# A change to a kernel

A Trainium2 kernel in raw Bass. Each change is traced through the code before it is run; then its result is given, and at the end why.

## The inputs

From the reference program:

~~~python
kernel_name = 'mk_flamingo_gated_d2_seqx_r4_f5c8e8'
~~~

The reference program's inputs, by name, type and shape:

~~~text
x: float32 [4, 512, 256]
ctx_1024: float32 [4, 512, 256]
mask_BxS2_bk1: bool [4, 512]
mask_SxS2_fk1: float32 [512, 512]
g_xattn: float32 [2]
g_ffn: float32 [2]
L0_xattn_relative_bias: float32 [1, 16, 512, 512]
L0_xattn_Wq: float32 [256, 256]
L0_xattn_bq: float32 [256]
L0_xattn_Wk: float32 [256, 256]
L0_xattn_bk: float32 [256]
L0_xattn_Wv: float32 [256, 256]
L0_xattn_bv: float32 [256]
L0_xattn_Wo: float32 [256, 256]
L0_xattn_bo: float32 [256]
L0_ffn_Wp1: float32 [256, 128]
L0_ffn_bp1: float32 [128]
L0_ffn_Wp2: float32 [128, 8]
L0_ffn_bp2: float32 [8]
L0_ffn_W1: float32 [8, 256, 512]
L0_ffn_b1: float32 [8, 512]
L0_ffn_W2: float32 [8, 512, 256]
L0_ffn_b2: float32 [8, 256]
L0_ffn_Wo: float32 [256, 256]
L0_ffn_bo: float32 [256]
L1_xattn_Wq: float32 [256, 256]
L1_xattn_bq: float32 [256]
L1_xattn_Wk: float32 [256, 256]
L1_xattn_bk: float32 [256]
L1_xattn_Wv: float32 [256, 256]
L1_xattn_bv: float32 [256]
L1_xattn_Wo: float32 [256, 256]
L1_xattn_bo: float32 [256]
L1_ffn_gate_w: float32 [8, 256]
L1_ffn_experts_gate_up: float32 [8, 704, 256]
L1_ffn_experts_down: float32 [8, 256, 352]
L1_ffn_shared_gate_w: float32 [704, 256]
L1_ffn_shared_up_w: float32 [704, 256]
L1_ffn_shared_down_w: float32 [256, 704]
L1_ffn_shared_expert_gate_w: float32 [1, 256]
~~~

## The kernel

This version passes the check below. Parts that the changes do not touch are left out, as marked.

~~~python
from contextlib import ExitStack
import concourse.bass as bass
from concourse import mybir
ALU = mybir.AluOpType
ACT = mybir.ActivationFunctionType
F32 = mybir.dt.float32
BF16 = mybir.dt.bfloat16
U32 = mybir.dt.uint32
U8 = mybir.dt.uint8
I32 = mybir.dt.int32
P = 128
HP = P // 2
B, S, D = 4, 512, 256
H, DH = 16, 16
N = B * S
DC = D // P
TT = N // P
QT = S // P
E0, F0, NAV = 8, 512, 128
E1, I1, SI = 8, 352, 704
# ... lines 21 to 26 stand in the diff
RUNS = [(0, 3), (3, 2), (5, 1)]
KS = DH * 6
PARTS = 8
STORED = 48 * (4 * B // PARTS)
EARLY = 1
SLOT_TILES = -(-(2 * TT + E1 - 1) // 4) * 4
USED_TILES = 2 * TT + E1 - 1
LAST_STEP = USED_TILES - (SLOT_TILES - 4)
def chunks(n):
    return [(a, min(P, n - a)) for a in range(0, n, P)]
def load_context(eng, w, a, layer, ld):
# ... lines 38 to 40 left out
    for b in range(B):
        eng.dma_start(w.cT[:, :, b * S:(b + 1) * S],
                      a["ctxT"].rearrange("(c p) n -> p c n", p=P)[:, :, b * S:(b + 1) * S]).then_inc(ld.ctx[b], 16)
# ... lines 44 to 64 left out
def load_bias(eng, at, bias_dram, hg, j):
    src = bias_dram.rearrange("(g j) (t p) k -> g j p t k", j=HG, p=P)
    eng.dma_start(at.bias[:, j, :, :], src[bass.ds(hg, 1), j, :, :, :].rearrange("g p t k -> (g p) t k")
                  ).then_inc(at.bias_loaded[j], 16)
def load_qk(eng, at, dram, per_head_bias, hg, b):
    for start, count in RUNS:
        rows = slice(start * DH, (start + count) * DH)
        for which, dst, first in ((0, at.qs, 3 - count), (1, at.ks, 0)):
            src = dram.qk[which, :, first:first + count, :, b * S:(b + 1) * S].rearrange(
                "(g j) s d t -> g (s d) j t", j=HG)
            eng.dma_start(dst[rows, b % 2, :, :], src[bass.ds(hg, 1)].rearrange("g p j t -> (g p) j t")
                          ).then_inc(at.qk_loaded[b % 2], 16)
    if per_head_bias:
        eng.dma_start(at.ks[KS:KS + 1, b % 2, :, :],
                      dram.keymask[b:b + 1, :].unsqueeze(1).to_broadcast([1, HG, S])
                      ).then_inc(at.qk_loaded[b % 2], 16)
def projection_phase(nc, sem, sb, w, at, a, dram, layer, ld, tag):
# ... lines 82 to 98 left out
    def part_rows(n, part):
        which, mo, b = place(n)
        return dram.qk[which, mo * H // 2:(mo + 1) * H // 2, part if which else 2 - part, :, b * S:(b + 1) * S]
    with nc.Block() as block:
        @block.sync
        def _(sp):
            if layer == 0:
                load_rest(sp, sb, w, at, a, layer, ld)
                sp.wait_ge(mask_kept, 1)
                sp.dma_start(dram.keymask, w.mf[:, :]).then_inc(mask_stored, 16)
            for n in range(NT):
                if n == NK + B:
# ... lines 111 to 114 left out
                    load_qk(sp, at, dram, layer == 0, 0, 0)
# ... lines 116 to 121 left out
        def _(pool):
            if layer == 0:
                nc.gpsimd.memset(sb.ident[:, :], 0.0).then_inc(consts, 1)
                pool.wait_ge(consts, 1)
                nc.gpsimd.affine_select(out=sb.ident[:, :], in_=sb.ident[:, :], compare_op=ALU.not_equal, fill=1.0,
                                        base=0, pattern=[[-1, P]], channel_multiplier=1).then_inc(consts, 1)
# ... lines 128 to 130 left out
            else:
                pool.nop().then_inc(consts, 3)
# ... lines 133 to 143 left out
        def _(pe):
# ... lines 145 to 156 left out
            def turn(g):
# ... lines 158 to 161 left out
                for c in range(DC):
                    for i in range(QT):
# ... lines 164 to 166 left out
                        last = nc.tensor.transpose(sb.ps[:, 4 + 2 * (g % 2) + c, i * P:(i + 1) * P],
                                                   sb.tok[:, t, c * P:(c + 1) * P], sb.ident[:, :])
                last.then_inc(turned, 1)
            def project(n):
# ... lines 171 to 178 left out
                for c in range(DC):
                    last = nc.tensor.matmul(sb.ps[:, n % 4, :], w.qk[:, which, c, mo * P:(mo + 1) * P],
                                            src[:, c, b * S:(b + 1) * S], start=(c == 0), stop=(c == DC - 1))
# ... lines 182 to 200 left out
        def _(act):
# ... lines 202 to 216 left out
            def keep_x(g):
                act.wait_ge(turned, g + 1)
                nc.scalar.activation(sb.xT[:, :, g * S:(g + 1) * S],
# ... lines 220 to 224 left out
            nc.scalar.activation(sb.std[:, :], sb.rstd[:, :], ACT.Sqrt).then_inc(std_ready, 1)
# ... lines 226 to 237 left out
        def _(dve):
# ... lines 239 to 249 left out
            def keep_v(v):
                dve.wait_ge(v_done, v + 1)
                nc.vector.tensor_tensor(
                    sb.v[:, 2 * v:2 * v + 2, :], sb.ps[:, 4 + v % 4, :].rearrange("p (a d) -> p a d", a=2),
                    w.bv[:, :].unsqueeze(1).to_broadcast([P, 2, D]), ALU.add).then_inc(v_copied, 1)
            def statistics(b):
                if layer == 0:
                    dve.wait_ge(ld.x[b], 16)
                for t in range(QT * b, QT * b + QT):
# ... lines 259 to 265 stand in the diff
                if b >= late:
                    cut_parts(b - late)
                statistics(b)
            for n in range(B - late, 4):
                cut_parts(n)
            for t in range(TT):
                dve.wait_ge(stats_done, t + 1)
                nc.vector.bn_aggr(sb.mv[:, t, :], sb.stats[:, t, :]).then_inc(mv_done, 1)
            dve.wait_ge(mv_done, TT)
            nc.vector.tensor_scalar(sb.rstd[:, :], sb.mv[:, :, 1], EPS, None, ALU.add).then_inc(var_ready, 1)
            if layer == 0:
                dve.wait_ge(ld.mask, 16)
                nc.vector.tensor_scalar(w.mf[:, :], w.m8[:, :].bitcast(U8), 1.0, -NEG, ALU.subtract, ALU.mult).then_inc(mask_kept, 1)
                dve.wait_ge(gates_ready, 1)
                nc.vector.tensor_scalar(sb.gate03[:, :], sb.gates[:, 2:3], 0.3, None, ALU.mult)
            dve.wait_ge(ld.q, 32)
            nc.vector.tensor_scalar(w.bqk[:, 0, :], w.bqk[:, 0, :], SCALE, None, ALU.mult).then_inc(q_scaled, 1)
            nc.vector.tensor_scalar(w.qk[:, 0, :, :], w.qk[:, 0, :, :], SCALE, None, ALU.mult).then_inc(q_scaled, 1)
            dve.wait_ge(std_ready, 1)
            nc.vector.reciprocal(sb.rstd[:, :], sb.std[:, :]).then_inc(rstd_ready, 1)
# ... lines 286 to 300 left out
            if layer == 1:
                dve.wait_ge(ld.mask, 16)
                nc.vector.tensor_scalar(at.bias[:, 0, :, :], at.bias[:, 0, :, :], MASK_C, None, ALU.mult)
            dve.wait_ge(ld.o, 32)
            nc.vector.tensor_scalar(w.bo[:, :], w.bo[:, :], sb.gates[:, layer:layer + 1], None, ALU.mult)
            for v in range(NV // 2, NV):
                keep_v(v)
def attention_phase(nc, sem, sb, at, dram, bias_dram, zeroed, tag):
# ... lines 309 to 325 left out
    zeros_ready = sem(tag + "zeros_ready")
    GROUPS = H // HG
    M = HG * B
    def groups(eng, body):
        for hg in range(GROUPS):
            body(hg, hg == 0, hg == GROUPS - 1)
# ... lines 332 to 334 left out
    for u in range(GROUPS * M * QT):
# ... lines 336 to 339 left out
    ring += [(out_done, GROUPS * B - 1 + 1), (out_done, GROUPS * B + 1)]
# ... lines 341 to 344 left out
    def slot(b, j):
        return j + HG * (b % 2) if j < HG - 1 else j
    with nc.Block() as block:
        @block.sync
        def _(sp):
            def body(hg, first, last):
                for j in range(2, HG) if first and per_head_bias else ():
                    load_bias(sp, at, bias_dram, 0, j)
                for i in range(PARTS) if first else ():
                    sp.wait_ge(at.stored[i], STORED)
                for b in range(1, B):
                    sp.wait_ge(scores_done, (hg * 4 + b) * 16 + 16)
                    load_qk(sp, at, dram, per_head_bias, hg, b)
                if not last:
                    sp.wait_ge(scores_done, (hg * 4 + 4) * 16 + 16)
                    load_qk(sp, at, dram, per_head_bias, hg + 1, 0)
                    for j in range(HG if per_head_bias else 0):
                        sp.wait_ge(biased, hg * 64 + 4 * (M - HG + j) + 4 + 2)
                        load_bias(sp, at, bias_dram, hg + 1, j)
            groups(sp, body)
        @block.tensor
        def _(pe):
            pe.nop().then_inc(scores_done, 32)
            def scores(hg, m, qts):
                b, j = m % M // HG, m % HG
                for qt in qts:
                    if j == 0 and qt == 0:
                        pe.wait_ge(qk_loaded[b % 2], (hg * 2 + (m // HG) // 2 + 1) * (16 * LOADS))
# ... lines 373 to 391 left out
            def values(hg, b, kt):
                pe.wait_ge(exp1 if kt >= 2 else exp0, hg * M + HG * b + HG + 1)
# ... lines 394 to 396 left out
                for j in range(HG):
                    pair = at.pT[:, slot(b, j), kt // 2 * 2:kt // 2 * 2 + 2, :].rearrange(
# ... lines 399 to 413 left out
            def body(hg, first, last):
                for m in range(M):
                    b, j = m // HG, m % HG
                    ahead = not (last and m + 2 >= M)
                    if not (first and b == 0):
                        values(*before(hg, b), j)
                    if ahead:
                        scores(hg, m + 2, (0, 1))
                    if j == 0 and not (first and b < 2):
                        turn_out(*before(*before(hg, b)))
                    turn(hg, m)
                    if ahead:
                        scores(hg, m + 2, (2, 3))
                if last:
                    turn_out(hg, B - 2)
                    for kt in range(QT):
                        values(hg, B - 1, kt)
                    turn_out(hg, B - 1)
            groups(pe, body)
        @block.vector
        def _(dve):
            dve.nop().then_inc(biased, 2)
            dve.nop().then_inc(out_done, 1)
            def add_bias(hg, m, qts):
                b, j = m % M // HG, m % HG
# ... lines 439 to 449 left out
            def turned_out(hg, b):
                return sb.ps[:, ring_bank(out_place[hg * B + b]), :].rearrange("p (t j w) -> p t j w", t=QT, j=HG)
            def invert_sums(hg, b):
                dve.wait_ge(out_turned, hg * B + b + 2)
                dve.wait_ge(out_done, hg * B + b + 1)
# ... lines 455 to 461 stand in the diff
                    ALU.mult).then_inc(out_done, 1)
            add_bias(0, 0, range(QT))
            add_bias(0, 1, range(QT))
            def body(hg, first, last):
                for m in range(M):
                    b, j = m // HG, m % HG
                    ahead = not (last and m + 2 >= M)
                    if ahead:
                        add_bias(hg, m + 2, (0, 1))
                    if j == 0 and not (first and b < 2):
                        invert_sums(*before(*before(hg, b)))
                        normalise(*before(*before(hg, b)))
                    if ahead:
                        add_bias(hg, m + 2, (2, 3))
                if last:
                    invert_sums(hg, B - 2)
                    normalise(hg, B - 2)
                    invert_sums(hg, B - 1)
                    normalise(hg, B - 1)
            groups(dve, body)
        @block.scalar
        def _(act):
            act.nop().then_inc(exp0, 1)
            act.nop().then_inc(exp1, 1)
            act.nop().then_inc(out_kept, 1)
# ... lines 487 to 494 left out
            def exps(hg, m, half, done):
                act.wait_ge(turned, (hg * M + m) * 2 + half + 1 + 8)
                nc.scalar.activation(at.pT[:, slot(m // HG, m % HG), 2 * half:2 * half + 2, :],
# ... lines 498 to 504 left out
            def body(hg, first, last):
                for m in range(M):
                    b, j = m // HG, m % HG
                    if j == 3 and not (first and b == 0):
                        keep_out(*before(hg, b))
                    exps(hg, m, 0, exp0)
                    exps(hg, m, 1, exp1)
                    if not (last and m + 2 >= M):
                        subtract_max(hg, m + 2, (0,))
                if last:
                    keep_out(hg, B - 1)
            groups(act, body)
        @block.gpsimd
        def _(pool):
            pool.nop().then_inc(turned, 8)
            pool.nop().then_inc(av_done, 2)
# ... lines 521 to 527 stand in the diff
                    s = at.s[m % 4][:, qt, :]
                    nc.gpsimd.tensor_tensor(s, at.nmax[:, m % 4, qt:qt + 1].to_broadcast([P, S]), s,
                                            ALU.subtract).then_inc(pool_less_max, 1)
            def keep_values(hg, b):
                pool.wait_ge(av_done, hg * B + b + 1)
                src = sb.v[:, b * QT:(b + 1) * QT, :].rearrange("p t (g f) -> p g t f", g=GROUPS)
                nc.gpsimd.tensor_copy(
                    at.vq[:, b % 2, :, :, 0:DH],
                    src[:, bass.ds(hg, 1), :, :].rearrange("p g t (j d) -> p (g t) j d", j=HG)).then_inc(v_ready, 1)
            subtract_max(0, 0, (1, 2, 3))
            subtract_max(0, 1, (1, 2, 3))
# ... lines 539 to 545 stand in the diff
                        keep_values(hg, m // HG)
                    if not (last and m + 2 >= M):
                        subtract_max(hg, m + 2, (1, 2, 3))
            groups(pool, body)
def output_phase(nc, sem, sb, w, tag, load, f, m):
# ... lines 551 to 557 left out
    def tile_of(buf, g):
        return buf.rearrange("p (b q) d -> p b q d", q=QT)[:, :, QT - 1 - g, :]
    def turned_tile_of(g):
        return sb.xT[:, :, :].rearrange("p c (b q s) -> p c b q s", b=B, q=QT)[:, :, :, QT - 1 - g, :]
    with nc.Block() as block:
# ... lines 563 to 566 left out
        def _(pe):
            def turn(g, bank):
                for c in range(DC):
                    for b in range(B):
                        last = nc.tensor.transpose(sb.ps[:, bank + c, b * P:(b + 1) * P],
                                                   tile_of(sb.tok, g)[:, b, c * P:(c + 1) * P], sb.ident[:, :])
# ... lines 573 to 584 left out
            def project(g):
                pe.wait_ge(tok_kept, g + 1)
                for v in range(2):
                    if g >= 2:
                        pe.wait_ge(added, 2 * (g - 2) + v + 1)
                    for i in range(2):
                        for c in range(DC):
                            last = nc.tensor.matmul(sb.ps[:, 4 + 2 * (g % 2) + v, i * D:(i + 1) * D],
# ... lines 593 to 640 left out
        def _(pool):
            for g in range(QT):
                xs = tile_of(sb.x, g)
                nc.gpsimd.tensor_tensor(xs, xs, w.bo[:, :].unsqueeze(1).to_broadcast([P, B, D]),
                                        ALU.add).then_inc(bias_added, 1)
        @block.scalar
        def _(act):
# ... lines 648 to 652 left out
            def root(g):
                act.wait_ge(var_ready, g + 1)
                nc.scalar.activation(sb.std[:, B * g:B * (g + 1)], sb.rstd[:, B * g:B * (g + 1)],
# ... lines 656 to 675 left out
        def _(dve):
            def add(g):
                dve.wait_ge(bias_added, g + 1)
                for v in range(2):
                    dve.wait_ge(proj_done, 2 * g + v + 1)
                    xs = tile_of(sb.x, g)[:, 2 * v:2 * v + 2, :]
                    nc.vector.scalar_tensor_tensor(xs, sb.ps[:, 4 + 2 * (g % 2) + v, :].rearrange("p (a d) -> p a d", a=2), w.gate, xs,
                                                   ALU.mult, ALU.add).then_inc(added, 1)
            def statistics(g):
                for b in range(B):
                    if b % 2 == 0:
                        dve.wait_ge(added, 2 * g + b // 2 + 1)
                    nc.vector.bn_stats(sb.stats[:, B * g + b, :], tile_of(sb.x, g)[:, b, :]).then_inc(stats_done, 1)
                for b in range(B):
                    dve.wait_ge(stats_done, B * g + b + 1)
                    nc.vector.bn_aggr(sb.mv[:, B * g + b, :], sb.stats[:, B * g + b, :]).then_inc(mv_done, 1)
                dve.wait_ge(mv_done, B * (g + 1))
                nc.vector.tensor_scalar(sb.rstd[:, B * g:B * (g + 1)], sb.mv[:, B * g:B * (g + 1), 1], EPS, None,
                                        ALU.add).then_inc(var_ready, 1)
            def normalise(g):
                dve.wait_ge(std_ready, g + 1)
                nc.vector.reciprocal(sb.rstd[:, B * g:B * (g + 1)], sb.std[:, B * g:B * (g + 1)]).then_inc(rstd_ready, 1)
                dve.wait_ge(rstd_ready, g + 1)
# ... lines 699 to 705 stand in the diff
                statistics(g)
                if g >= 1:
                    normalise(g - 1)
            normalise(QT - 1)
            if f is not None:
# ... lines 711 to 717 left out
                nc.vector.tensor_scalar(f.bo[:, :], f.bo[:, :], sb.gate03[:, 0:1], None, ALU.mult)
def routed_ffn_phase(nc, sem, sb, f, args, prefetch, tag):
# ... lines 720 to 723 left out
    with nc.Block() as block:
        @block.tensor
        def _(pe):
            def up(b, mo):
# ... lines 728 to 732 left out
                for c in range(DC):
                    last = nc.tensor.matmul(sb.ps[:, n % 4, :], f.w1[:, b % 2, c, mo * P:(mo + 1) * P],
                                            sb.xT[:, c, b * S:(b + 1) * S], start=(c == 0), stop=(c == DC - 1))
# ... lines 736 to 745 left out
            def project(b):
                pe.wait_ge(down_kept, DC * (b + 1))
                for v in range(2):
                    if b >= 1:
                        pe.wait_ge(added, 2 * (b - 1) + v + 1)
                    for i in range(2):
                        t = 2 * v + i
                        for c in range(DC):
                            last = nc.tensor.matmul(sb.ps[:, 6 + v, i * D:(i + 1) * D],
# ... lines 755 to 780 left out
        def _(dve):
            for b in range(B):
# ... lines 783 to 788 left out
                for v in range(2):
# ... lines 790 to 792 left out
                    xs = sb.x[:, t:t + 2, :].rearrange("p a d -> p (a d)")
                    nc.vector.scalar_tensor_tensor(xs, sb.ps[:, 6 + v, :], f.gate03, xs,
                                                   ALU.mult, ALU.add).then_inc(added, 1)
        @block.gpsimd
        def _(pool):
            for v in range(TT // 2):
                xs, hs = sb.x[:, 2 * v:2 * v + 2, :], f.gh[:, v % 2, :, :]
                nc.gpsimd.tensor_tensor(xs, xs, f.bo[:, :].unsqueeze(1).to_broadcast([P, 2, D]),
# ... lines 801 to 807 stand in the diff
        @block.sync
        def _(sp):
            for b in range(2, B):
# ... lines 811 to 814 left out
def load_routed(sp, f, args, b):
    e = sp.value_load(f.idx[b:b + 1, 0:1], min_val=0, max_val=E0 - 1)
    for dst, src in ((f.w1, args["L0_ffn_W1"]), (f.w2, args["L0_ffn_W2"])):
        sp.dma_start(dst[:, b % 2, :, :], src[bass.ds(e, 1), :, :].rearrange("e (c p) f -> (e p) c f", p=P)
                     ).then_inc(f.loaded[b % 2], 16)
    for dst, src in ((f.b1, args["L0_ffn_b1"]), (f.b2, args["L0_ffn_b2"])):
        sp.dma_start(dst[:, b % 2, :], src[bass.ds(e, 1), :, :].rearrange("e p c -> (e p) c")
                     ).then_inc(f.loaded[b % 2], 16)
def mixture_phase(nc, sem, sb, m, args, scr, zeroed, out):
    E, IC, ST = E1, chunks(I1), SLOT_TILES
# ... lines 825 to 827 left out
    slots_ready, scattered = sem("slots_ready"), sem("scattered")
# ... lines 829 to 834 left out
    xg_loaded = [sem(f"xg_loaded{i}") for i in range(4)]
    x_turned = sem("x_turned")
# ... lines 837 to 839 left out
    prod_done = sem("prod_done")
    h_turned = sem("h_turned")
    hT_kept = sem("hT_kept")
# ... lines 843 to 849 stand in the diff
        return half * UP + b * len(IC) + i
    early_blocks = [(0, b) for b in range(B)] + [(1, b) for b in range(EARLY)]
    late_blocks = [(1, b) for b in range(EARLY, B)]
    def down_bank(half, b, q):
        return 4 + (q if (half, b) in late_blocks else q % 2)
    def tiles(eng, body):
        body(0, True, False)
        with eng.Fori(1, ST // 4 - 1) as it:
            body(it, False, False)
        body(ST // 4 - 1, False, True)
    def step_tiles(last):
        return LAST_STEP if last else 4
# ... lines 862 to 869 stand in the diff
            for i, (a, n) in enumerate(IC):
                sp.dma_start(m.dn[0:n, :, i, :], args["down"][0:E, a:a + n, :].rearrange("e p f -> p e f")
                             ).then_inc(experts_loaded, 16)
            sp.wait_ge(scattered, 16 * 2 * TT)
# ... lines 874 to 892 stand in the diff
                sp.dma_start(out[b].rearrange("(t p) d -> p t d", p=P), sb.x[:, b * QT:(b + 1) * QT, :]
                             ).then_inc(out_done, 16)
            sp.wait_ge(out_done, 16 * B)
        @block.gpsimd
        def _(pool):
# ... lines 898 to 901 left out
            nc.gpsimd.affine_select(out=m.tri[:, 0, :], in_=m.tri[:, 0, :], compare_op=ALU.is_gt, fill=0.0,
                                    base=0, pattern=[[1, P]], channel_multiplier=-1).then_inc(padded, 1)
            pool.wait_ge(padded, 3)
            nc.gpsimd.iota(m.count_i[:, :], pattern=[[1, ST]], base=0, channel_multiplier=0).then_inc(padded, 1)
            pool.wait_ge(padded, 4)
            nc.gpsimd.tensor_copy(m.count[:, :], m.count_i[:, :]).then_inc(padded, 1)
# ... lines 908 to 928 stand in the diff
            pe.nop().then_inc(h_turned, 2)
            pe.nop().then_inc(down_done, 2)
            def shared_up(half, b):
                for i, (a, n) in enumerate(IC):
# ... lines 933 to 935 left out
                    for g in range(2):
                        for c in range(DC):
                            last = nc.tensor.matmul(sb.ps[0:n, 2 * (k % 2) + g, :],
                                                    m.sgu[:, half, c, g * I1 + a:g * I1 + a + n],
                                                    sb.xT[:, c, b * S:(b + 1) * S], start=(c == 0), stop=(c == DC - 1))
                    last.then_inc(s_up, 1)
            def shared_down(half, b):
                pe.wait_ge(s_prod, half * UP + (b + 1) * len(IC))
                for q in range(QT):
# ... lines 945 to 947 left out
                    elif d >= 2:
                        pe.wait_ge(x_added, d - 1)
                    for i, (a, n) in enumerate(IC):
                        last = nc.tensor.matmul(sb.ps[:, down_bank(half, b, q), 0:D], m.h[0:n, b % 2, i, q * P:(q + 1) * P],
# ... lines 952 to 968 left out
            def turn_x(it, u):
                pe.wait_ge(xg_loaded[u % 4], (it + (u // 4 + 1)) * 16)
                pe.wait_ge(xT_kept, it * 4 + (u + 1))
                for c in range(DC):
                    last = nc.tensor.transpose(sb.ps[:, 4, c * P:(c + 1) * P], m.xg[:, u % 4, c * P:(c + 1) * P],
                                               sb.ident[:, :])
                last.then_inc(x_turned, 1)
            def up(it, u, e):
                pe.wait_ge(xT_kept, it * 4 + (u + 2))
                pe.wait_ge(prod_done, it * 4 + (u + 1))
                for g in range(2):
                    for c in range(DC):
                        last = nc.tensor.matmul(
                            sb.ps[:, 2 * (u % 2) + g, 0:I1], m.xgT[:, u % 2, c, :],
                            m.gu[:, bass.ds(e, 1), c, g * I1:(g + 1) * I1].rearrange("p e f -> p (e f)"),
                            start=(c == 0), stop=(c == DC - 1))
                last.then_inc(up_done, 1)
            def turn_h(it, u):
                pe.wait_ge(prod_done, it * 4 + (u + 3))
                pe.wait_ge(hT_kept, it * 4 + (u + 1))
                for i in range(len(IC)):
                    last = nc.tensor.transpose(sb.ps[:, 5, i * P:(i + 1) * P], m.hs[:, u % 2, i * P:(i + 1) * P],
                                               sb.ident[:, :])
                last.then_inc(h_turned, 1)
            def down(it, u, e):
                pe.wait_ge(hT_kept, it * 4 + (u + 2))
                pe.wait_ge(y_kept, it * 4 + (u + 1))
                for i, (a, n) in enumerate(IC):
                    last = nc.tensor.matmul(sb.ps[:, 6 + u % 2, 0:D], m.hT[0:n, u % 2, i, :],
                                            m.dn[0:n, bass.ds(e, 1), i, :].rearrange("p e f -> p (e f)"),
                                            start=(i == 0), stop=(i == len(IC) - 1))
                last.then_inc(down_done, 1)
            def expert_of(it, u):
                col = m.tile_expert[0:1, :].rearrange("p (i u) -> p i u", u=4)[:, bass.ds(it, 1), u]
# ... lines 1003 to 1009 left out
            def body(it, first, last):
                earlier = None if first else expert_of(it - 1, 3)
                for u in range(step_tiles(last)):
                    expert = expert_of(it, u)
                    if not (first and u == 0):
                        turn_h(it, u - 1)
                    up(it, u, expert)
                    if not (last and u == LAST_STEP - 1):
                        turn_x(it, u + 1)
                    if not (first and u == 0):
                        down(it, u - 1, earlier)
                    earlier = expert
                if last:
                    turn_h(it, LAST_STEP - 1)
                    down(it, LAST_STEP - 1, earlier)
            tiles(pe, body)
            pe.wait_ge(prod_done, USED_TILES + 2)
            pe.wait_ge(hT_kept, USED_TILES + 1)
            shared_up(*late_blocks[0])
            pe.wait_ge(y_kept, USED_TILES + 2)
# ... lines 1030 to 1034 left out
        def _(act):
            act.nop().then_inc(xT_kept, 1)
            act.nop().then_inc(hT_kept, 1)
# ... lines 1038 to 1049 left out
            def keep_x(it, u):
                act.wait_ge(x_turned, it * 4 + (u + 1 + 4))
# ... lines 1052 to 1064 left out
            def body(it, first, last):
                for u in range(step_tiles(last)):
                    if not (first and u == 0):
                        keep_h(it, u - 1)
                    silu(it, u)
                    if not (last and u == LAST_STEP - 1):
                        keep_x(it, u + 1)
                if last:
                    keep_h(it, LAST_STEP - 1)
            tiles(act, body)
            shared_silu(late_blocks)
        @block.vector
        def _(dve):
            dve.nop().then_inc(prod_done, 2)
            dve.nop().then_inc(y_kept, 2)
# ... lines 1080 to 1084 left out
            def by_expert(col):
                return col.to_broadcast([P, TT, E])
            def gating():
# ... lines 1088 to 1099 left out
                link(nc.vector.tensor_tensor(m.e[:, :, :], m.e[:, :, :], by_expert(m.rsum[:, :].unsqueeze(2)), ALU.mult))
# ... lines 1101 to 1107 left out
                iota = m.count[:, 0:E].unsqueeze(1).to_broadcast([P, TT, E])
                dve.wait_ge(padded, 5)
                for c in range(2):
                    link(nc.vector.tensor_tensor(m.hot[:, c, :, :], iota, by_expert(m.idxf[:, :, c:c + 1]), ALU.is_equal))
                nc.vector.tensor_tensor(m.hot[:, 2, :, :], m.hot[:, 0, :, :], m.hot[:, 1, :, :], ALU.add).then_inc(hot_ready, 1)
                for c in range(2):
                    link(nc.vector.tensor_tensor(m.sel[:, :, :], m.hot[:, c, :, :], m.e[:, :, :], ALU.mult))
# ... lines 1115 to 1117 left out
                link(nc.vector.tensor_scalar(m.w[:, :, :], m.w[:, :, :], m.gate, None, ALU.mult))
            def slots():
# ... lines 1120 to 1123 left out
                for e in range(E):
                    last = nc.vector.tensor_tensor_scan(m.upto[:, :, e], m.tri[:, 1, 0:TT], m.total[:, :, e], 0.0,
                                                        ALU.mult, ALU.add)
                link(last)
                link(nc.vector.tensor_scalar(m.edge[:, :], m.count[:, 0:TT], float(P), None, ALU.mult))
                link(nc.vector.tensor_tensor(m.above[:, :, :], m.upto[:, TT - 1, :].unsqueeze(2).to_broadcast([P, E, TT]),
                                             m.edge[:, :].unsqueeze(1).to_broadcast([P, E, TT]), ALU.is_gt))
                link(nc.vector.tensor_reduce(m.tiles[:, :], m.above[:, :, :], mybir.AxisListType.X, ALU.add))
                link(nc.vector.tensor_tensor_scan(m.ends[:, :], m.tri[:, 1, 0:E], m.tiles[:, :], 0.0, ALU.mult, ALU.add))
                link(nc.vector.tensor_tensor(m.starts[:, :], m.ends[:, :], m.tiles[:, :], ALU.subtract))
                link(nc.vector.tensor_scalar(m.starts[:, :], m.starts[:, :], float(P), None, ALU.mult))
                link(nc.vector.tensor_tensor(m.upto[:, :, :], m.upto[:, :, :], m.total[:, :, :], ALU.subtract))
                link(nc.vector.tensor_tensor(m.upto[:, :, :], m.upto[:, :, :], before, ALU.add))
                link(nc.vector.tensor_tensor(m.upto[:, :, :], m.upto[:, :, :],
                                             m.starts[:, :].unsqueeze(1).to_broadcast(tile), ALU.add))
                for c in range(2):
                    link(nc.vector.tensor_tensor(m.sel[:, :, :], m.hot[:, c, :, :], m.upto[:, :, :], ALU.mult))
                    link(nc.vector.tensor_reduce(m.slotf[:, c, :], m.sel[:, :, :], mybir.AxisListType.X, ALU.add))
                link(nc.vector.tensor_copy(m.slot[:, :, :], m.slotf[:, :, :]))
                link(nc.vector.tensor_tensor(m.past[:, :, :], m.count[:, :].unsqueeze(2).to_broadcast([P, ST, E]),
                                             m.ends[:, :].unsqueeze(1).to_broadcast([P, ST, E]), ALU.is_ge))
# ... lines 1145 to 1147 left out
            def shared_prod(half, b):
                for i, (a, n) in enumerate(IC):
# ... lines 1150 to 1153 left out
                    nc.vector.tensor_tensor(m.h[0:n, b % 2, i, :], m.g[0:n, k % 2, :],
                                            sb.ps[0:n, 2 * (k % 2) + 1, :], ALU.mult).then_inc(s_prod, 1)
            def shared_add(half, b):
                for q in range(QT):
                    t = b * QT + q
                    dve.wait_ge(s_down, half * TT + t + 1)
                    nc.vector.scalar_tensor_tensor(sb.x[:, t, :], sb.ps[:, down_bank(half, b, q), 0:D], m.w[:, 2, t:t + 1],
# ... lines 1161 to 1173 stand in the diff
            shared_prod(0, 1)
            shared_add(0, 0)
            slots()
            for n in range(2, len(early_blocks)):
# ... lines 1178 to 1180 left out
            def prod(it, u):
                dve.wait_ge(silu_done, it * 4 + (u + 1))
                dve.wait_ge(h_turned, it * 4 + (u + 1))
                nc.vector.tensor_tensor(m.hs[:, u % 2, 0:I1], m.gs[:, u % 2, :], sb.ps[:, 2 * (u % 2) + 1, 0:I1],
# ... lines 1185 to 1191 stand in the diff
                    prod(it, u)
                    if u:
                        keep_y(it, u - 1)
                    elif not first:
                        keep_y(it - 1, 3)
                if last:
                    keep_y(it, LAST_STEP - 1)
            tiles(dve, body)
# ... lines 1200 to 1213 left out
def build(nc, a, out):
    ctx = ExitStack()
    with ctx:
        names = [0]
        layer_sems, used = [ctx.enter_context(ExitStack())], []
        def sem(name):
            used.append(layer_sems[0].enter_context(nc.semaphore(name)))
            return used[-1]
# ... lines 1222 to 1224 left out
                return stack.enter_context(nc.sbuf_tensor(f"{name}_{names[0]}", shape, dt))
            return made
        def dram(name, shape, dt):
# ... lines 1228 to 1234 stand in the diff
        sb.mv = buf("mv", [P, TT, 2], F32)
        sb.std = buf("std", [P, TT], F32)
        sb.rstd = buf("rstd", [P, TT], F32)
        sb.gates = buf("gates", [P, 4], F32)
        sb.rawg = buf("rawg", [P, 4], F32)
# ... lines 1240 to 1253 stand in the diff
            ld.k, ld.v, ld.q, ld.o, ld.mask, ld.gates = [made(s) for s in ("k", "v", "q", "o", "mask", "gates")]
            ld.x, ld.ctx = [made(f"x{b}") for b in range(B)], [made(f"ctx{b}") for b in range(B)]
            return ld
        def attention_buffers(layer, at, made):
            sb.v = made("v", [P, TT, D], F32)
            at.bias = made("bias", [P, HG if layer == 0 else 1, QT, S], F32)
            at.qs = made("qs", [P, 2, HG, S], BF16)
            at.ks = made("ks", [P, 2, HG, S], BF16)
            at.vq = made("vq", [P, 2, QT, HG, VW], F32)
        def projection_buffers(made):
            aw.qk = made("qk", [P, 2, DC, D], F32)
            aw.v = made("v", [P, DC, D], F32)
            aw.bqk = made("bqk", [P, 2, DC], F32)
            aw.bv = made("bv", [P, D], F32)
            aw.cT = made("cT", [P, DC, N], F32)
            sb.rest = made("rest", [P, 4, S], F32)
            sb.parts = made("parts", [P, PARTS, 3, S], BF16)
            aw.m8 = made("m8", [B, S // 4], U32)
            aw.mf = made("mf", [B, S], BF16)
# ... lines 1273 to 1276 left out
        for layer in range(2):
            at.qk_loaded = [sem(f"qk_loaded{i}") for i in range(2)]
            at.bias_loaded = [sem(f"bias_loaded{j}") for j in range(HG)]
            dr = Names()
            dr.qk, dr.keymask, dr.xs = scratch.qk[layer], scratch.keymask, scratch.xs
            projection_phase(nc, sem, sb, aw, at, a, dr, layer, ld, f"p{layer}_")
            pm.close()
            with ExitStack() as am:
                buf = buffers(am)
                s01 = buf("s", [P, 2, QT, S], F32)
                at.s = [s01[:, i, :, :] for i in range(2)] + [
                    sb.xT[:, i, :].rearrange("p (t k) -> p t k", t=QT) for i in range(2)]
                at.pT = buf("pT", [P, 2 * HG - 1, QT, S], F32)
                at.oT = buf("oT", [P, S], F32)
                at.nmax = buf("nmax", [P, 4, QT], F32)
                at.rsum = buf("rsum", [P, QT, HG], F32)
                zeroed = sem("zeroed") if layer == 1 else None
                attention_phase(nc, sem, sb, at, dr, a["bias"] if layer == 0 else None, zeroed, f"a{layer}_")
# ... lines 1295 to 1300 left out
            aw.gate = sb.gates[:, layer:layer + 1]
            with ExitStack() as fm:
                if layer == 0:
# ... lines 1304 to 1308 left out
                    f.wo = buf("wo", [P, DC, D], F32)
                    f.bo = buf("bo", [P, D], F32)
# ... lines 1311 to 1313 left out
                    f.idx = buf("idx", [B, E0], U32)
                    f.w1 = buf("w1", [P, 2, DC, F0], F32)
                    f.w2 = buf("w2", [P, 2, F0 // P, D], F32)
                    f.b1 = buf("b1", [P, 2, F0 // P], F32)
                    f.b2 = buf("b2", [P, 2, DC], F32)
                    f.h = buf("h", [P, 2, F0 // P, S], F32)
                    f.rT = buf("rT", [P, DC, S], F32)
                    f.gh = buf("gh", [P, 2, 2, D], F32)
                    f.gate, f.gate03, f.scaled = sb.gates[:, 2:3], sb.gate03[:, 0:1], sem("hid_scaled")
# ... lines 1323 to 1348 left out
                else:
# ... lines 1350 to 1356 left out
                    m.idx = buf("idx", [P, TT, 8], U32)
# ... lines 1358 to 1363 left out
                    m.count_i = buf("count_i", [P, SLOT_TILES], I32)
                    m.count = buf("count", [P, SLOT_TILES], F32)
# ... lines 1366 to 1369 left out
                    m.tiles = buf("tiles", [P, E1], F32)
# ... lines 1371 to 1373 left out
                    m.slot = buf("slot", [P, 2, TT], U32)
                    m.past = buf("past", [P, SLOT_TILES, E1], F32)
                    m.tile_f = buf("tile_f", [P, SLOT_TILES], F32)
                    m.tile_expert = buf("tile_expert", [P, SLOT_TILES], I32)
                    m.sgu = buf("sgu", [P, 2, DC, 2 * I1], F32)
                    m.sdn = buf("sdn", [P, 2, 3, D], F32)
                    m.gu = buf("gu", [P, E1, DC, 2 * I1], F32)
# ... lines 1381 to 1387 stand in the diff
                    m.hT = buf("hT", [P, 2, 3, P], F32)
                    m.y = buf("y", [P, 4, D], F32)
                    m.yg = [sb.tok, buf("yg", [P, TT, D], F32)]
                    m.gate = sb.gates[:, 3:4]
# ... lines 1392 to 1394 left out
                    mixture_phase(nc, sem, sb, m, a, scratch, zeroed, out)
# ... lines 1396 to 1416 left out
def kernel(**inputs):
# ... lines 1418 to 1422 left out
    gate, up = i["L1_ffn_shared_gate_w"], i["L1_ffn_shared_up_w"]
    down = i["L1_ffn_shared_down_w"]
    gate_up = _np.concatenate([i["L1_ffn_experts_gate_up"]] + [
        _np.concatenate([gate[h * I1:(h + 1) * I1], up[h * I1:(h + 1) * I1]], 0)[None] for h in range(2)], 0)
    downs = _np.concatenate([i["L1_ffn_experts_down"]] + [down[None, :, h * I1:(h + 1) * I1] for h in range(2)], 0)
    laid = {
        "x": i["x"],
        "ctxT": i["ctx_1024"].reshape(N, D).T,
# ... lines 1431 to 1454 left out
    out = nc.dram_tensor("out_0", (B, S, D), F32, kind="ExternalOutput").ap()
# ... lines 1456 to 1458 left out
~~~

## The check

Each version is built for the chip and then run in the instruction-level simulator with its race detector on. The run must end, and the outputs must be finite and agree with the reference within bounds. A version can fail by a data race, a semaphore race, a deadlock, NaN or inf, wrong values, a read of memory that it has not written, or a refusal by the build. The simulator fills memory that was never written with NaN and refuses most reads of bytes that still belong to an earlier tile.

## Change 1, to the kernel above

~~~diff
--- before.py
+++ after.py
@@ -21,6 +21,7 @@
 HG = 4
 VW = 32
 SCALE = 1.0 / DH ** 0.5
+DW = D + 4
 EPS = 1e-5
 NEG = -1.0e30
 MASK_C = -1000000000.0
@@ -259,7 +260,7 @@
                     nc.vector.bn_stats(sb.stats[:, t, :], sb.x[:, t, :]).then_inc(stats_done, 1)
             def normalise(b):
                 for t in range(QT * b, QT * b + QT):
-                    nc.vector.tensor_scalar(sb.tok[:, t, :], sb.x[:, t, :], sb.mv[:, t, 0:1], sb.rstd[:, t:t + 1],
+                    nc.vector.tensor_scalar(sb.tok[:, t, 0:D], sb.x[:, t, :], sb.mv[:, t, 0:1], sb.rstd[:, t:t + 1],
                                             ALU.subtract, ALU.mult).then_inc(norm_done, 1)
             late = 0 if layer == 0 else 2
             for b in range(B):
@@ -455,7 +456,7 @@
                 nc.vector.reciprocal(at.rsum[:, :, :], turned_out(hg, b)[:, :, :, DH]).then_inc(sums_ready, 1)
             def normalise(hg, b):
                 dve.wait_ge(sums_ready, hg * B + b + 1)
-                dst = sb.tok[:, b * QT:(b + 1) * QT, :].rearrange("p t (g f) -> p g t f", g=GROUPS)
+                dst = sb.tok[:, b * QT:(b + 1) * QT, 0:D].rearrange("p t (g f) -> p g t f", g=GROUPS)
                 nc.vector.tensor_tensor(
                     dst[:, bass.ds(hg, 1), :, :].rearrange("p g t (j d) -> p (g t) j d", j=HG),
                     turned_out(hg, b)[:, :, :, 0:DH], at.rsum[:, :, :].unsqueeze(3).to_broadcast([P, QT, HG, DH]),
@@ -521,7 +522,11 @@
             pool.nop().then_inc(out_turned, 1)
             if zeroed is not None:
                 nc.gpsimd.memset(sb.zeros[:, :], 0.0).then_inc(zeros_ready, 1)
-                pool.wait_ge(zeros_ready, 1)
+                nc.gpsimd.iota(sb.spare[:, :, :], pattern=[[P, SLOT_TILES], [0, DW - D]], base=2 * N,
+                               channel_multiplier=1).then_inc(zeros_ready, 1)
+                pool.wait_ge(zeros_ready, 2)
+                pool.dma_start(dram.xs.rearrange("(r p) d -> p r d", p=P)[:, :, D:DW],
+                               sb.spare[:, :, :].bitcast(F32)).then_inc(zeroed, 16)
             def subtract_max(hg, m, qts):
                 for qt in qts:
                     pool.wait_ge(biased, hg * 64 + 4 * m + qt + 1 + 2)
@@ -539,7 +544,7 @@
             def body(hg, first, last):
                 if zeroed is not None:
                     pool.dma_start(dram.xs.rearrange("(g r p) d -> g p r d", g=GROUPS, p=P)[
-                        bass.ds(hg, 1), :, :, :].rearrange("g p r d -> (g p) r d"),
+                        bass.ds(hg, 1), :, :, 0:D].rearrange("g p r d -> (g p) r d"),
                         sb.zeros[:, :].unsqueeze(1).to_broadcast([P, SLOT_TILES // GROUPS, D])).then_inc(zeroed, 16)
                 for m in range(M):
                     if m % HG == 1:
@@ -699,7 +704,7 @@
                 dve.wait_ge(tok_turned, g + 1)
                 for b in range(B):
                     k = B * g + b
-                    nc.vector.tensor_scalar(tile_of(sb.tok, g)[:, b, :], tile_of(sb.x, g)[:, b, :], sb.mv[:, k, 0:1],
+                    nc.vector.tensor_scalar(tile_of(sb.tok, g)[:, b, 0:D], tile_of(sb.x, g)[:, b, :], sb.mv[:, k, 0:1],
                                             sb.rstd[:, k:k + 1], ALU.subtract, ALU.mult).then_inc(norm_done, 1)
             for g in range(QT):
                 add(g)
@@ -801,7 +806,7 @@
                                         ALU.add).then_inc(hid_added, 1)
                 if v >= 2:
                     pool.wait_ge(hid_added, 2 * (v - 1))
-                nc.gpsimd.tensor_scalar(hs, sb.tok[:, 2 * v:2 * v + 2, :], f.gate, None, ALU.mult).then_inc(f.scaled, 1)
+                nc.gpsimd.tensor_scalar(hs, sb.tok[:, 2 * v:2 * v + 2, 0:D], f.gate, None, ALU.mult).then_inc(f.scaled, 1)
                 pool.wait_ge(f.scaled, v + 1)
                 pool.wait_ge(hid_added, 2 * v + 1)
                 nc.gpsimd.tensor_tensor(xs, xs, hs, ALU.add).then_inc(hid_added, 1)
@@ -843,7 +848,8 @@
     down_done = sem("down_done")
     y_kept = sem("y_kept")
     y_stored = [sem(f"y_stored{i}") for i in range(4)]
-    y_gathered = [sem(f"y_gathered{b}") for b in range(B)]
+    y_loaded = [sem(f"y_loaded{b}") for b in range(B)]
+    id_kept, rows_named = sem("id_kept"), sem("rows_named")
     y_added = sem("y_added")
     out_done = sem("out_done")
     def shared_tile(half, b, i):
@@ -862,8 +868,6 @@
     with nc.Block() as block:
         @block.sync
         def _(sp):
-            for u in range(4):
-                sp.nop().then_inc(y_stored[u], 16)
             for e in range(E):
                 sp.dma_start(m.gu[:, e, :, :], args["gate_up"][e].rearrange("(c p) f -> p c f", p=P)
                              ).then_inc(experts_loaded, 16)
@@ -874,19 +878,19 @@
             def slot_tile(buf, it, u):
                 return buf.rearrange("(i u p) d -> i u p d", u=4, p=P)[
                     bass.ds(it, 1), u, :, :].rearrange("i p d -> (i p) d")
-            def store(it, u):
-                sp.wait_ge(y_kept, it * 4 + (u + 1 + 2))
-                sp.dma_start(slot_tile(scr.ys, it, u), m.y[:, u, :]).then_inc(y_stored[u], 16)
             def body(it, first, last):
-                for u in range(4):
-                    if u < step_tiles(last):
-                        sp.wait_ge(x_turned, it * 4 + (u + 1))
-                        sp.dma_start(m.xg[:, u, :], slot_tile(scr.xs, it, u)).then_inc(xg_loaded[u], 16)
-                    if not first:
-                        store(it - 1, u)
-                for u in range(step_tiles(last) if last else 0):
-                    store(it, u)
+                for u in range(step_tiles(last)):
+                    sp.wait_ge(x_turned, it * 4 + (u + 1))
+                    sp.wait_ge(id_kept, it * 4 + (u + 1))
+                    sp.dma_start(m.xg[:, u, :], slot_tile(scr.xs, it, u)).then_inc(xg_loaded[u], 16)
             tiles(sp, body)
+            for u in range(4):
+                sp.wait_ge(y_stored[u], 16 * (ST // 4 - (0 if u < LAST_STEP else 1)))
+            for b in range(B):
+                for c in range(2):
+                    sp.dma_start(m.yg[c][:, QT * b:QT * (b + 1), 0:D],
+                                 scr.ys[c * N + b * S:c * N + (b + 1) * S, :].rearrange("(t p) d -> p t d", p=P)
+                                 ).then_inc(y_loaded[b], 16)
             for b in range(B):
                 sp.wait_ge(y_added, 2 * QT * (b + 1))
                 sp.wait_ge(x_added, TT + QT * (b + 1))
@@ -908,21 +912,46 @@
             pool.wait_ge(padded, 5)
             nc.gpsimd.memset(m.hs[:, :, I1:len(IC) * P], 0.0).then_inc(padded, 1)
             pool.nop().then_inc(x_turned, 4)
-            pool.wait_ge(zeroed, 16 * (H // HG))
+            pool.nop().then_inc(id_kept, 4)
+            nc.gpsimd.memset(sb.tok[:, :, D:DW], 0.0).then_inc(rows_named, 1)
+            pool.wait_ge(rows_named, 1)
+            nc.gpsimd.iota(sb.tok[:, :, D].bitcast(I32), pattern=[[P, TT]], base=0,
+                           channel_multiplier=1).then_inc(rows_named, 1)
+            pool.wait_ge(rows_named, 2)
+            pool.wait_ge(zeroed, 16 * (H // HG + 1))
             pool.wait_ge(slots_ready, 1)
-            for t in range(TT):
-                for c in range(2):
+            for c in range(2):
+                if c == 1:
+                    pool.wait_ge(scattered, 16 * TT)
+                    nc.gpsimd.iota(sb.tok[:, :, D].bitcast(I32), pattern=[[P, TT]], base=N,
+                                   channel_multiplier=1).then_inc(rows_named, 1)
+                    pool.wait_ge(rows_named, 3)
+                for t in range(TT):
                     pool.indirect_dma_start(
                         out=scr.xs, out_offset=bass.IndirectOffsetOnAxis(ap=m.slot[:, c, t:t + 1], axis=0),
                         in_=sb.tok[:, t, :], in_offset=None).then_inc(scattered, 16)
-            for u in range(4):
-                pool.wait_ge(y_stored[u], 16 * (1 + ST // 4 - (0 if u < LAST_STEP else 1)))
-            for t in range(TT):
-                for c in range(2):
-                    pool.indirect_dma_start(
-                        out=m.yg[c][:, t, :], out_offset=None, in_=scr.ys[0:USED_TILES * P, :],
-                        in_offset=bass.IndirectOffsetOnAxis(ap=m.slot[:, c, t:t + 1], axis=0)
-                    ).then_inc(y_gathered[t // QT], 16)
+            def keep_id(it, u):
+                pool.wait_ge(xg_loaded[u], (it + 1) * 16)
+                if it:
+                    pool.wait_ge(y_stored[u], it * 16)
+                nc.gpsimd.tensor_copy(m.id[:, u:u + 1], m.xg[:, u, D:D + 1].bitcast(U32)).then_inc(id_kept, 1)
+            def scatter_y(it, u):
+                pool.wait_ge(id_kept, it * 4 + (u + 1 + 4))
+                pool.wait_ge(y_kept, it * 4 + (u + 1 + 2))
+                pool.indirect_dma_start(
+                    out=scr.ys, out_offset=bass.IndirectOffsetOnAxis(ap=m.id[:, u:u + 1], axis=0),
+                    in_=m.y[:, u, :], in_offset=None).then_inc(y_stored[u], 16)
+            def body(it, first, last):
+                for u in range(step_tiles(last)):
+                    keep_id(it, u)
+                    if u:
+                        scatter_y(it, u - 1)
+                    elif not first:
+                        scatter_y(it - 1, 3)
+                if last:
+                    scatter_y(it, LAST_STEP - 1)
+            for it in range(ST // 4):
+                body(it, it == 0, it == ST // 4 - 1)
         @block.tensor
         def _(pe):
             pe.nop().then_inc(up_done, 2)
@@ -1161,13 +1190,13 @@
                                                    sb.x[:, t, :], ALU.mult, ALU.add).then_inc(x_added, 1)
             def expert_add(b):
                 dve.wait_ge(x_added, b * QT + QT)
-                dve.wait_ge(y_gathered[b], 16 * 2 * QT)
+                dve.wait_ge(y_loaded[b], 16 * 2)
                 for c in range(2):
                     for q in range(QT):
                         t = b * QT + q
                         if c == 1:
                             dve.wait_ge(y_added, 2 * QT * b + q + 1)
-                        nc.vector.scalar_tensor_tensor(sb.x[:, t, :], m.yg[c][:, t, :], m.w[:, c, t:t + 1],
+                        nc.vector.scalar_tensor_tensor(sb.x[:, t, :], m.yg[c][:, t, 0:D], m.w[:, c, t:t + 1],
                                                        sb.x[:, t, :], ALU.mult, ALU.add).then_inc(y_added, 1)
             gating()
             shared_prod(0, 0)
@@ -1185,7 +1214,7 @@
                                         ALU.mult).then_inc(prod_done, 1)
             def keep_y(it, u):
                 dve.wait_ge(down_done, it * 4 + (u + 1 + 2))
-                dve.wait_ge(y_stored[u], (it + 1) * 16)
+                dve.wait_ge(id_kept, it * 4 + (u + 1 + 4))
                 nc.vector.tensor_copy(m.y[:, u, :], sb.ps[:, 6 + u % 2, 0:D]).then_inc(y_kept, 1)
             def body(it, first, last):
                 for u in range(step_tiles(last)):
@@ -1228,7 +1257,7 @@
             return nc.dram_tensor(name, shape, dt, kind="Internal").ap()
         sb, buf = Names(), buffers(ctx)
         sb.x = buf("x", [P, TT, D], F32)
-        sb.tok = buf("tok", [P, TT, D], F32)
+        sb.tok = buf("tok", [P, TT, DW], F32)
         sb.xT = buf("xT", [P, DC, N], F32)
         sb.ident = buf("ident", [P, P], F32)
         sb.stats = buf("stats", [P, TT, 6], F32)
@@ -1240,14 +1269,15 @@
         sb.gate03 = buf("gate03", [P, 1], F32)
         sb.warm = buf("warm", [P, 2], F32)
         sb.zeros = buf("zeros", [P, D], F32)
+        sb.spare = buf("spare", [P, SLOT_TILES, DW - D], I32)
         sb.ps = ctx.enter_context(nc.psum_tensor("ps", [P, 8, 512], F32))
         aw = Names()
         aw.o = buf("o", [P, DC, D], F32)
         aw.bo = buf("bo", [P, D], F32)
         scratch = Names()
         scratch.keymask = dram("keymask_scratch", [B, S], BF16)
-        scratch.xs = dram("slots_in", [SLOT_TILES * P, D], F32)
-        scratch.ys = dram("slots_out", [SLOT_TILES * P, D], F32)
+        scratch.xs = dram("slots_in", [SLOT_TILES * P, DW], F32)
+        scratch.ys = dram("slots_out", [2 * N + SLOT_TILES * P, D], F32)
         scratch.qk = [dram(f"qk_scratch{i}", [2, H, 3, DH, N], BF16) for i in range(2)]
         def input_loads(layer):
             ld, made = Names(), lambda name: ctx.enter_context(nc.semaphore(f"L{layer}_{name}_loaded"))
@@ -1381,7 +1411,8 @@
                     m.dn = buf("dn", [P, E1, 3, D], F32)
                     m.g = buf("g", [P, 2, S], F32)
                     m.h = buf("h", [P, 2, 3, S], F32)
-                    m.xg = buf("xg", [P, 4, D], F32)
+                    m.xg = buf("xg", [P, 4, DW], F32)
+                    m.id = buf("id", [P, 4], U32)
                     m.xgT = buf("xgT", [P, 2, DC, P], F32)
                     m.gs = buf("gs", [P, 2, I1], F32)
                     m.hs = buf("hs", [P, 2, 3 * P], F32)
~~~

### Trace

1. Hunks in order.
- `DW = D + 4` = 260.
- Both layer-norm `normalise` functions, attention `normalise` and the routed `hs` read use `sb.tok[..., 0:D]`.
- Layer-1 attention, Pool: iota into `sb.spare`, `zeros_ready` awaited at 2, a DMA to `xs[:, :, D:DW]` on `zeroed`; the zero DMAs narrow to `0:D`.
- Semaphores: `y_gathered` becomes `y_loaded`; `id_kept`, `rows_named` are new.
- SP: the `y_stored` nops and `store` go; `xg` loads also wait on `id_kept`; plain loads from `scr.ys` into `m.yg`.
- Pool in the mixture: memset and iota into `sb.tok[:, :, D:DW]`, scatter with c outermost, `keep_id`, `scatter_y`; the gathers go.
- DVE: `expert_add` waits on `y_loaded`; `keep_y` waits on `id_kept`.
- Buffers: `tok` [P,16,260], `spare` [P,40,4] I32, `xs` [5120,260], `ys` [9216,256], `xg` [P,4,260], `id` [P,4] U32.

2. Constants. N = 2048, TT = 16, USED_TILES = 39, SLOT_TILES = 40, LAST_STEP = 39 − 36 = 3, ST//4 = 10 trips. SBUF grows by 256 + 640 + 64 + 16 bytes per partition; the total cannot be formed from the printed lines.

3. Does any printed use of `sb.tok` still assume width 256? The transposes read `c*P:(c+1)*P` for c = 0, 1, so columns 0..255. `tile_of` keeps `d` free. The attention `rearrange` splits `0:D` into 4 groups of 64. `turn_x` reads `m.xg[:, u % 4, c*P:(c+1)*P]`. All stay below column 256. Uses in omitted lines cannot be checked.

4. Filling `xs`. The `spare` iota gives 4096 + 128r + p in all four columns, at most 9215, the last row of `ys`. The `(r p)` view puts that value in row 128r + p. The DMA follows `pool.wait_ge(zeros_ready, 2)`, which needs both the memset and the iota. Its runs are 16 bytes: 128 × 40 = 5120 runs, 320 per engine. The skill's "Debugging Trainium Hangs" lists descriptor overflow on the Pool queue as a hang cause; each existing zero DMA has 1280 runs, so this one is four times larger. It is a residual risk, not a shown fault. Columns 256..259 and 0..255 are disjoint. `zeroed` ends at 16 × 5 = 80, matching `16 * (H // HG + 1)`.

5. Who writes `sb.tok[:, :, D:DW]` before the scatter reads it? The memset writes all four columns; `rows_named` ≥ 1 precedes the iota into column 256 (128t + p, the token number, matching `(t p)` in the output). `rows_named` ≥ 2 precedes the c = 0 scatters. No other engine touches these columns. For c = 1, `pool.wait_ge(scattered, 16 * TT)` = 256 needs all 16 first scatters, as nothing else has been issued on that semaphore, so the second iota overwrites only finished reads. `rows_named` ≥ 3 precedes the second batch. SP's `scattered` ≥ 512 is the full count.

6. `id_kept` counts: nop 4, then +1 per `keep_id` in Pool order; tile n = 4it + u brings it to n + 5. Can a nop's increment be confused with the others? Only Pool increments it, and the first `keep_id` waits on `xg_loaded`, which depends on SP waiting for `id_kept` ≥ 1, which only the nop can give.

7. SP load of tile n into `xg[:, u]` waits `x_turned` ≥ n + 1 and `id_kept` ≥ n + 1. For n = 0..3 the nops suffice. For n = 4, `id_kept` ≥ 5 means `keep_id(0,0)` has read slot 0. For n = 38, ≥ 39 means `keep_id` of tile 34, also slot 2. Both readers of the slot have finished. `xg_loaded[u]` has one DMA in flight at a time, so `(it + 1) * 16` in `keep_id` names one load.

8. Is `m.id[:, u]` overwritten while a scatter still reads it as offsets? `keep_id(it, u)` waits `y_stored[u]` ≥ 16·it. With the nops removed, `y_stored[u]` counts only `scatter_y(·, u)`. For (1,0): 16 is `scatter_y(0,0)`. For (1,3): `scatter_y(0,3)`, issued just after `keep_id(1,0)`, so earlier in Pool order. For (9,2): 144 is `scatter_y(8,2)`. The copy is U32 to U32 on Pool, SBUF only, at byte 1024 of the slot, and the values are below 2^24, so exact. The Pool loop is a Python `range`, so `if it:` is static.

9. `scatter_y(it, u)` waits `id_kept` ≥ n + 5, completion of its own `keep_id`. The skill's "GPSIMD Engine Reference" warns that consecutive Pool instructions are no barrier; this wait supplies one. It waits `y_kept` ≥ n + 3; with the nop of 2 that is `keep_y(n)`.

10. The `y_stored` wait was removed from `keep_y`: can `m.y[:, u]` be overwritten while the scatter of tile n − 4 reads it? `keep_y(n)` waits `id_kept` ≥ n + 5, completion of `keep_id(it, u)`, which started only after `y_stored[u]` ≥ 16·it, completion of that scatter. For `keep_y(it - 1, 3)` at it = 1: 0 + 8 = tile 3 + 5. The chain holds through two semaphores.

11. Any cycle? Pool order: keep_id 0, keep_id 1, scatter 0, keep_id 2, scatter 1, and so on. Scatter n needs `keep_y(n)`, which needs `down(n)` and `keep_id(n)`. PE issues `turn_x(n+2)` before `down(n)`, so load n + 2 must land; it needs `id_kept` ≥ n + 3, `keep_id(n−2)`, issued earlier on Pool. `keep_id(n+1)` needs load n + 1 and scatter n − 3, both earlier. `down(n)` needs `keep_y(n−2)`. Before the loop, the nops come ahead of `slots_ready`, and the scatters depend on no tile work. No cycle appears.

12. Final counts. Slots 0..2 get 10 scatters, slot 3 gets 9 (tiles 3..35). SP waits 160, 160, 160, 144, matching `16 * (ST // 4 - ...)`. All writes to `ys` land before the loads.

13. Are rows 0..4095 of `ys` all written, once? Each (c, token) has one slot row, carrying id cN + token. Total slot tiles are at most 32 + 7 = 39, all processed. Padding rows keep unique ids from 4096 up, so no index repeats within a DMA, which the skill's "DMA: Bandwidth & Descriptors" requires, nor across DMAs. The loads read `c*N + b*S` onward with `(t p)`, giving token 128t + p at partition p.

14. `m.yg[0]` is `sb.tok`: its loads overwrite columns 0..255 after `scattered` ≥ 512, earlier on SP. `m.yg[1]` is 256 wide, and `0:D` covers it. `y_loaded[b]` takes two DMAs; the wait of 32 is the full count. The output stores follow the loads on SP, and of SP's work `y_added` depends only on loads already issued.

15. No certain fault was found. The riskiest new access is DVE's rewrite of `m.y[:, u]`, closed by `pool.wait_ge(y_stored[u], it * 16)` together with the `id_kept` wait. Remaining doubt lies in the SBUF total, the strided bitcast iota, the 16-byte-run DMA and omitted uses of `sb.tok`. The version is expected to pass.

Verdict before the run: it passes the check (chance of passing: 70 in 100).

### Result

The version passed the check. It also gave the right result on a Trainium2 chip.

## Why change 1 passed

A near version read memory that it had not written, or went out of bounds:

~~~text
RuntimeError: Attempt to read data for sbuf tensor tok_2 (id: 7) accessed memory that's partially uninitialized
~~~

From that version to this one (the hunks that bear on the fault; 9 others are left out):

~~~diff
--- before.py
+++ after.py
@@ -915,8 +914,10 @@
             pool.nop().then_inc(x_turned, 4)
             pool.nop().then_inc(id_kept, 4)
+            nc.gpsimd.memset(sb.tok[:, :, D:DW], 0.0).then_inc(rows_named, 1)
+            pool.wait_ge(rows_named, 1)
             nc.gpsimd.iota(sb.tok[:, :, D].bitcast(I32), pattern=[[P, TT]], base=0,
                            channel_multiplier=1).then_inc(rows_named, 1)
-            pool.wait_ge(rows_named, 1)
-            pool.wait_ge(zeroed, 16 * (H // HG))
+            pool.wait_ge(rows_named, 2)
+            pool.wait_ge(zeroed, 16 * (H // HG + 1))
             pool.wait_ge(slots_ready, 1)
             for c in range(2):
@@ -925,5 +926,5 @@
                     nc.gpsimd.iota(sb.tok[:, :, D].bitcast(I32), pattern=[[P, TT]], base=N,
                                    channel_multiplier=1).then_inc(rows_named, 1)
-                    pool.wait_ge(rows_named, 2)
+                    pool.wait_ge(rows_named, 3)
                 for t in range(TT):
                     pool.indirect_dma_start(
~~~

The change widens `sb.tok` to `DW` = 260 columns. The printed normalisation writes cover only `0:D`, while the slot scatter reads a whole row with `in_=sb.tok[:, t, :]`. The new iota writes only `sb.tok[:, :, D]`, column 256. Columns 257..259, 3 × 4 = 12 bytes per row, need another writer.

That writer is `nc.gpsimd.memset(sb.tok[:, :, D:DW], 0.0)`. `pool.wait_ge(rows_named, 1)` keeps the iota after it, so the ids are not zeroed. `pool.wait_ge(rows_named, 2)` puts both writes before the first scatter, and the second-batch wait moves from 2 to 3 to count the extra increment.

The near version lacks this memset in the hunk shown. The `zeroed` wait differs there too, but it counts DMAs into `xs` in DRAM and cannot initialise `tok`. The message says a read of `tok_2` "accessed memory that's partially uninitialized". The message names the tensor but not the instruction; the reader is likely the c = 0 scatter, the printed read that spans columns 257..259. The deciding rule comes from the message: every byte that a read such as this scatter's covers must have been written, even padding that nothing later uses. The kernel before the change has the same `in_=sb.tok[:, t, :]` line, protected by `tok` being `D` wide and fully written by `normalise`.

Downstream code reads only columns 0..256 of `m.xg`, so the unwritten bytes would likely not alter the output on a chip (not run).

The trace in hindsight. Step 5 decided it: it asked who writes `sb.tok[:, :, D:DW]` and closed on the memset and the `rows_named` waits. Step 15 named the rewrite of `m.y[:, u]` as riskiest, whereas the near version's message concerns `tok`. The build, simulator and chip results settle the open doubts: SBUF space, the strided bitcast iota, the 5120-run DMA on Pool, and omitted uses of `sb.tok`. Steps 2 and 3 flagged left-out lines. Step 11 relied on the ScalarE chain (`keep_x`, `keep_h`, `silu`), only partly printed. Step 13 relied on the slot computation, whose `before` and `m.total` definitions are left out.

To carry over. When an SBUF buffer is widened with extra columns and a full-row read such as `sb.tok[:, t, :]` is left in place, find a writer for every added column, padding included, and a wait that orders it before that read.
